# A change to a kernel

A Trainium2 kernel in raw Bass. Each change is traced through the code before it is run; then its result is given, and at the end why.

## The inputs

From the reference program:

~~~python
kernel_name = 'mk_vit_tower_d1_tok_img1024_r4_5ddfb6'
~~~

The reference program's inputs, by name, type and shape:

~~~text
x: float32 [128, 3, 224, 224]
L0_tok_W: float32 [256, 768]
L0_tok_b: float32 [256]
L0_attn_w_lqkv: float32 [128, 384]
L0_attn_b_lqkv: float32 [384]
L0_attn_w_gqkv: float32 [128, 384]
L0_attn_b_gqkv: float32 [384]
L0_attn_w_comp: float32 [1024, 256]
L0_attn_b_comp: float32 [256]
L0_attn_w_lproj: float32 [128, 128]
L0_attn_b_lproj: float32 [128]
L0_attn_w_gproj: float32 [128, 128]
L0_attn_b_gproj: float32 [128]
L0_attn_w_gate: float32 [256, 2]
L0_attn_b_gate: float32 [2]
L0_ffn_w_gate: float32 [1024, 256]
L0_ffn_w_up: float32 [1024, 256]
L0_ffn_w_down: float32 [256, 1024]
~~~

## The kernel

This version passes the check below. Parts that the changes do not touch are left out, as marked.

~~~python
from contextlib import ExitStack
import concourse.bass as bass
from concourse import mybir
F32 = mybir.dt.float32
BF16 = mybir.dt.bfloat16
I16 = mybir.dt.int16
ALU = mybir.AluOpType
ACT = mybir.ActivationFunctionType
AX_X = mybir.AxisListType.X
P = 128
IMAGES, CHANNELS, SIDE, PATCH = 128, 3, 224, 16
TOK = (SIDE // PATCH) ** 2
E = 256
LD = E // 2
KP = CHANNELS * PATCH * PATCH // P
HEADS, HD = 8, 16
R = 4
GI = 4
GT = GI * TOK
NG = IMAGES // GI
TP = 112
NT = GT // TP
# ... lines 23 to 28 left out
HALF = INNER // 2
NK = INNER // P
PARTS = 3
# ... lines 32 to 40 left out
OW = LD + 2
SLOTS = GI + 1
# ... lines 43 to 45 left out
PIECES = tuple(2 if s == GLOBAL else 3 for s in range(SLOTS))
D_BANKS = sum(PIECES)
BATCHES = ((0, 3), (3, NT))
EARLY = 3
EMBED_BANK = (4, 5, 6, 6, 5, 6, 6)
O_BANK = (0, 1, 0, 1, 0, 2, 3)
MOMENTS = 4
# ... lines 53 to 72 stand in the diff
def chunks(s):
    return 0 if s >= SLOTS else G_CHUNKS if s == GLOBAL else CHUNKS
def score_bank_uses():
    uses = [("c", 0, c) for c in range(CHUNKS)]
    for s in range(SLOTS):
# ... lines 78 to 80 left out
USE = {u: k for k, u in enumerate(score_bank_uses())}
S_BANKS = len(USE)
def build(nc, a, out):
    ctx = ExitStack()
    with ctx:
        def sb(name, shape, dt):
            return ctx.enter_context(nc.sbuf_tensor(name, shape, dt))
        def sem(name):
            return ctx.enter_context(nc.semaphore(name))
        w_tok = sb("w_tok", [P, KP, E], F32)
        b_tok = sb("b_tok", [TP, E], F32)
# ... lines 92 to 96 left out
        b_c = sb("b_c", [P, 1], F32)
        w_o = sb("w_o", [P, 2, OW], F32)
        w_gate = sb("w_gate", [P, 2, 2], F32)
# ... lines 100 to 105 stand in the diff
        w_mean = sb("w_mean", [P, 3], F32)
        w_scale = sb("w_scale", [P, 3], F32)
        w_inv = sb("w_inv", [P, 3], F32)
# ... lines 109 to 120 left out
        xt = sb("xt", [P, KP, GT], F32)
# ... lines 122 to 151 left out
        aot = sb("aot", [P, GT], F32)
        gaot = sb("gaot", [P, GT], F32)
        pr = sb("pr", [TP, NT, 2, OW], F32)
# ... lines 155 to 158 left out
        h2 = sb("h2", [TP, NT, E], F32)
# ... lines 160 to 170 left out
        sg = sb("sg", [TP, 2, HALF], F32)
        prod = sb("prod", [TP, 2, INNER], F32)
        pq = sb("pq", [TP, 4, 6], F32)
        p16 = sb("p16", [TP, 2, INNER], I16)
        ptt = sb("ptt", [P, 2, NK, TP], BF16)
        res = sb("res", [TP, 2, E], F32)
# ... lines 177 to 180 left out
        bank = [ctx.enter_context(nc.psum_tensor(f"bank{i}", [P, 512], F32)) for i in range(8)]
        S = {n: sem(n) for n in (*ONCE, *(n for names in EACH_GROUP.values() for n in names))}
# ... lines 183 to 207 left out
        def _(sp):
# ... lines 209 to 232 left out
            def feed_forward(g, more):
                for t in range(NT):
                    if more and t == 3:
                        spread_pair(g + 1, 0)
                    if more and t == 5:
                        spread_global(g + 1)
                    if more and t == 6:
                        spread_pair(g + 1, 1)
                    sp.wait_ge(S["res_ready"], at(g, NT, t + 1))
                    sp.dma_start(o_dram[g, t * TP:(t + 1) * TP, :], res[:, t % 2, :]
                                 ).then_inc(S[f"out{t % 2}"], 16)
# ... lines 244 to 253 left out
        def _(pe):
            for n in EACH_GROUP["tensor"]:
                pe.sem_inc(S[n], 1)
            mm = pe.matmul
            def setup():
                pe.wait_ge(S["consts"], PARTS)
                pe.wait_ge(S["ones_set"], 1)
                pe.wait_ge(S["w_in"], 16 * len(SETUP))
                for j in range(2):
                    m = mm(bank[0][:, 2 * j:2 * j + 2], w_ot[:, j, :], w_gate[:, j, :], start=True, stop=True)
                m.then_inc(S["wo_ps"], 1)
                pe.wait_ge(S["ocb"], 1)
                for j in range(2):
                    m = mm(bank[1][0:TP, 0:2], b_ocb[:, j, :], w_gate[:, j, :], start=(j == 0), stop=(j == 1))
                m.then_inc(S["bo_ps"], 1)
                for j in range(3):
                    pe.wait_ge(S["raw_sum"], j + 1)
                    mm(bank[1 + j][:, 0:1], ones[:, :], w_sum[:, j:j + 1], start=True, stop=True).then_inc(S["tot_ps"], 1)
            def embed(g, t):
                if t == 0:
                    pe.wait_ge(S["x_in"], at(g, 16, 16))
                else:
# ... lines 276 to 284 stand in the diff
                pe.wait_ge(S["ln1t_ready"], at(g, NT, t))
                for k in range(2):
                    m = pe.transpose(bank[7][:, k * TP:(k + 1) * TP], ln1[:, t % 2, k * P:(k + 1) * P],
                                     id_f[0:TP, 0:TP])
                m.then_inc(S["ln1t_ps"], 1)
            def project_qk(g, n):
                i, pair = n % 2, n // 2
                if n == 0:
                    pe.wait_ge(S["ln1t_ready"], at(g, NT, -(-PAIR // TP)))
                    pe.wait_ge(S["h_ready"], at(g, NT, NT))
                else:
                    pe.wait_ge(S["rest_ready"], at(g, 4, n))
                    if n == 2:
                        pe.wait_ge(S["gv_ready"], at(g, 1, 1))
                mm(bank[6][:, 0:PAIR], w_l[:, i * LD:(i + 1) * LD], ln1t[:, 0, pair * PAIR:(pair + 1) * PAIR],
                   start=True, stop=True).then_inc(S["qk_ps"], 1)
            def project_v(g, pair):
                if pair == 0:
                    pe.wait_ge(S["grest_ready"], at(g, 2, 2))
# ... lines 304 to 363 left out
            def turn_shifts(g, s):
                pe.wait_ge(S["mpart_ready"], at(g, SLOTS, s + 1))
# ... lines 366 to 373 left out
            def scores_t(g, s, j):
                if j == 0:
                    pe.wait_ge(S["s_read"], at(g, S_BANKS, USE["m", s] + 1))
                d = sum(PIECES[:s]) + j
                if d >= 2:
                    pe.wait_ge(S["exp_ready"], at(g, D_BANKS, d - 1))
# ... lines 380 to 386 stand in the diff
                if s == GLOBAL:
                    for p, b in enumerate(two):
                        mm(b[0:CP, 0:HEADS * CT], id_b[:, 0:CP], mask_gt[:, :, :].rearrange("p h c -> p (h c)"),
                           start=True, stop=False, skip_group_check=True)
                        c0 = (2 * j + p) * CT
                        for hd in range(HEADS):
                            o = b[0:CP, hd * CT:(hd + 1) * CT]
                            mm(o, gks[:, hd, c0:c0 + CP], gqs[:, hd, c0:c0 + CT], start=False, stop=False,
                               skip_group_check=True)
                            m = mm(o, pick[:, hd, 0:CP], mt[:, s % 2, j, CP * p:CP * p + CT],
                                   start=False, stop=True, skip_group_check=True)
                elif j < 2:
                    for i in range(4):
# ... lines 400 to 404 left out
                        mm(o, ks[:, hd, c0:c0 + K0], qs[:, hd, c0:c0 + TOK], start=False, stop=False,
                           skip_group_check=True)
                        m = mm(o, pick[:, hd, :], mt_row(s), start=False, stop=True, skip_group_check=True)
                else:
                    for hd in range(HEADS):
# ... lines 410 to 416 left out
                        m = mm(o, pick[:, hd, 0:K1], mt[:, s % 2, 1, 0:K1], start=False, stop=True,
                               skip_group_check=True)
# ... lines 419 to 461 left out
            def attention(g):
                for s in range(SLOTS):
# ... lines 464 to 479 left out
                    for j in range(3):
# ... lines 481 to 491 left out
                        if s == SLOTS - 1 and j < 2:
                            project_out(g, 0, 2 * j, 2 - j)
            def project_out(g, i, skip=0, count=NT):
                first, last = BATCHES[i]
                pe.wait_ge(S["aot_ready"], at(g, SLOTS, 3 if i == 0 else SLOTS))
# ... lines 497 to 505 stand in the diff
                turn_heads(g, SLOTS - 2)
                weigh(g, SLOTS - 1, 0)
                weigh(g, SLOTS - 1, 1)
                if more:
                    embed(g + 1, 0)
                turn_out(g, SLOTS - 1)
                if more:
                    embed(g + 1, 1)
                turn_heads(g, SLOTS - 1)
                turn_z(g, 0)
                project_out(g, 1)
                if more:
                    embed(g + 1, 2)
# ... lines 519 to 525 left out
            def up(g, t, half):
# ... lines 527 to 530 left out
                else:
                    pe.wait_ge(S["pr_ready"], at(g, NT, NT))
# ... lines 533 to 538 left out
            def turn_prod(g, t):
                pe.wait_ge(S["p16_ready"], at(g, NT, t + 1))
                if t:
                    pe.wait_ge(S["ptt_ready"], at(g, NT, t))
                b = bank[4][:, :].bitcast(BF16)
                for k in range(NK):
                    m = pe.transpose(b[:, k * TP:(k + 1) * TP], p16[:, t % 2, k * P:(k + 1) * P].bitcast(BF16),
                                     id_b[0:TP, 0:TP])
                m.then_inc(S["pt_ps"], 1)
# ... lines 548 to 554 stand in the diff
            def feed_forward(g, more):
                for t in range(NT):
                    carried = more and t + 2 < NT
                    up(g, t, 0)
                    if more and t == 0:
# ... lines 560 to 562 left out
                        embed(g + 1, EARLY)
# ... lines 564 to 566 left out
                    if t + 1 < NT and t != 2:
                        if more:
                            pe.wait_ge(S["ln1t_ready"], at(g + 1, NT, min(t + 2, NT)))
# ... lines 570 to 606 left out
                if more:
                    project_v(g + 1, 1)
                    for c in range(CHUNKS // 2, CHUNKS):
# ... lines 610 to 615 stand in the diff
                    turn_ln1(0, t - 1)
            turn_ln1(0, NT - 1)
            project_qk(0, 0)
# ... lines 619 to 625 left out
            pe.wait_ge(S["clipped"], 6)
            pe.wait_ge(S["bo_ready"], 1)
# ... lines 628 to 637 left out
        def _(act):
            for n in EACH_GROUP["scalar"]:
                act.sem_inc(S[n], 1)
            def ident(dst, src, bias=0.0, scale=1.0):
                return act.activation(dst, src, ACT.Identity, bias=bias, scale=scale)
            def setup():
                act.wait_ge(S["w_in"], 16 * len(SETUP))
                act.wait_ge(S["ones_set"], 1)
# ... lines 646 to 651 stand in the diff
                    act.wait_ge(S["v_ps"], at(g, 2, 0))
                act.copy(ln1t[:, :, t * TP:(t + 1) * TP],
                         bank[7][:, 0:2 * TP].rearrange("p (k c) -> p k c", k=2)).then_inc(S["ln1t_ready"], 1)
            def normalise1(g, t):
                act.wait_ge(S["nb1_ready"], at(g, NT, t + 1))
                act.wait_ge(S["ln1t_ps"], at(g, NT, t - 1) if t >= 1 else at(g, NT, 0))
                b = slice(t % MOMENTS, t % MOMENTS + 1)
                ident(ln1[:, t % 2, :], h[:, t, :], bias=nb1[:, b], scale=rs1[:, b]).then_inc(S["ln1_ready"], 1)
            def high_part(g, n):
# ... lines 661 to 663 left out
                ident(part[:, n, 0, :], bank[6][:, 0:PAIR], bias=b_l[:, n % 2:n % 2 + 1]).then_inc(S["hi_ready"], 1)
            def keep_values(g, pair):
                act.wait_ge(S["v_ps"], at(g, 2, pair + 1))
                if pair == 0:
                    act.wait_ge(S["av_ps"], at(g, SLOTS, 0))
                src = bank[7][:, :].rearrange("p (i j h d) -> p i j h d", i=2, j=2, h=HEADS)
                for i in range(2):
                    act.copy(va[:, 2 * pair + i, :, 0:HD], src[:, i, 0, :, :]).then_inc(S["v_ready"], 1)
# ... lines 672 to 675 left out
            def high_global(g):
# ... lines 677 to 682 left out
                act.copy(vg[:, :, :, 0:HD], bank[6][0:CP, :].rearrange("p (i h d) -> p i h d", i=GI, h=HEADS)
                         ).then_inc(S["gv_ready"], 1)
            def exps(g, s):
                if s >= 2:
                    act.wait_ge(S["av_ps"], at(g, SLOTS, s - 1))
                for j in range(PIECES[s]):
                    d = sum(PIECES[:s]) + j
                    act.wait_ge(S["st_ps"], at(g, D_BANKS, d + 1))
                    lo = 3 + 2 * (d % 2)
                    if s == GLOBAL:
                        for p in range(2):
                            c = (2 * j + p) * HEADS * CT
                            m = act.activation(pt0[0:CP, s % 2, :, :].rearrange("p h c -> p (h c)")[:, c:c + HEADS * CT],
                                               bank[lo + p][0:CP, 0:HEADS * CT], ACT.Exp, scale=HD ** -0.5)
                    elif j < 2:
                        for p in range(2):
                            hd = 4 * j + 2 * p
                            m = act.activation(pt0[:, s % 2, hd:hd + 2, :].rearrange("p h c -> p (h c)"),
                                               bank[lo + p][:, 0:PAIR], ACT.Exp, scale=HD ** -0.5)
                    else:
                        for p in range(2):
# ... lines 704 to 711 stand in the diff
                    act.wait_ge(S["tb_ps"], at(g, SLOTS, s - 1))
                act.copy(ots[:, s % 2, :, 0:TOK],
                         bank[7][:, 0:2 * TOK].rearrange("p (k c) -> p k c", k=2)).then_inc(S["ot_ready"], 1)
            def keep_heads(g, s):
                act.wait_ge(S["at_ps"], at(g, SLOTS, s + 1))
                if s == 0:
                    act.wait_ge(S["o_ps"], at(g, NT, 0))
                if s != GLOBAL:
                    m = ident(aot[:, image(s) * TOK:(image(s) + 1) * TOK], bank[2][:, 0:TOK], bias=b_l[:, 2:3])
# ... lines 721 to 724 left out
            def gate_exp(g, i):
                b = slice(*BATCHES[i])
                act.wait_ge(S["lcen_ready"], at(g, 2, i + 1))
                act.activation(lg[:, b, :], lg[:, b, :], ACT.Exp).then_inc(S["lexp_ready"], 1)
            def attention(g):
                for s in range(SLOTS + 1):
                    if s >= 2:
                        keep_heads(g, s - 2)
                    if s >= 1:
# ... lines 734 to 744 stand in the diff
                    act.wait_ge(S["up_ps"], at(g, 2 * NT, 2 * t - 2))
                act.copy(zt[:, t % 2, :, :],
                         bank[7][:, :].bitcast(I16)[:, 512:512 + 2 * TP].rearrange("p (k c) -> p k c", k=2)
                         ).then_inc(S["zt_ready"], 1)
            def silu(g, t, half):
                n = 2 * t + half
                act.wait_ge(S["up_ps"], at(g, 2 * NT, n + 1))
                if half == 0 and t in (BATCHES[0][0], BATCHES[1][0]):
                    act.wait_ge(S["au_ready"], at(g, 2, 1 if t == 0 else 2))
                act.wait_ge(S["prod_ready"], at(g, 2 * NT, n - 1) if n >= 1 else at(g, 2 * NT, 0))
                act.activation(sg[:, half, :], bank[2 * half][0:TP, :], ACT.Silu,
                               scale=au[:, 0, t:t + 1]).then_inc(S["sg_ready"], 1)
            def quantise(g, t):
                act.wait_ge(S["pf_ready"], at(g, NT, t + 1))
                if t >= 2:
                    act.wait_ge(S["pt_ps"], at(g, NT, t - 1))
                act.activation(p16[:, t % 2, :], prod[:, t % 2, :], ACT.Copy,
                               scale=pq[:, t % 4, 3:4]).then_inc(S["p16_ready"], 1)
            def quantise_ln2(g, t):
# ... lines 764 to 767 left out
                act.activation(z16[:, t % 2, :], y2[:, t, :], ACT.Copy, scale=zq[:, 3, t:t + 1]
                               ).then_inc(S["z_ready"], 1)
            def normalise2(g, t):
                if t in (BATCHES[0][0], BATCHES[1][0]):
                    act.wait_ge(S["nb2_ready"], at(g, 2, 1 if t == 0 else 2))
                if t == 0:
# ... lines 774 to 784 stand in the diff
                        silu(g, t, 1)
                        keep_ln1t(g + 1, 0)
                        keep_ln1t(g + 1, 1)
# ... lines 788 to 790 left out
                    elif t + 1 < NT:
                        keep_z(g, t + 1)
                    if t != 2 and not (more and t == 0):
                        silu(g, t, 1)
                    if t == 1:
                        for n in range(*BATCHES[1]):
                            normalise2(g, n)
                    if more and t + 2 < NT:
# ... lines 799 to 804 stand in the diff
                        high_global(g + 1)
# ... lines 806 to 813 stand in the diff
                    if more and t + 2 < NT:
                        keep_ln1t(g + 1, t + 2)
                    if more and t == 3:
                        high_part(g + 1, 1)
                    if more and t == 4:
# ... lines 819 to 831 stand in the diff
            high_global(0)
            high_part(0, 2)
            high_part(0, 3)
            keep_values(0, 0)
# ... lines 836 to 843 stand in the diff
            for n in EACH_GROUP["vector"]:
                dve.sem_inc(S[n], 1)
            def tt(o, x0, x1, op):
                return dve.tensor_tensor(o, x0, x1, op)
            def ts(o, x0, s1, s2, op0, op1=None):
                return dve.tensor_scalar(o, x0, s1, s2, op0, op1) if op1 is not None else \
                    dve.tensor_scalar(o, x0, s1, s2, op0)
            def setup():
                dve.memset(ones[:, :], 1.0).then_inc(S["ones_set"], 1)
                dve.wait_ge(S["w_in"], 16 * len(SETUP))
                dve.wait_ge(S["wo_ps"], 1)
                dve.tensor_copy(w_o[:, :, LD:OW], bank[0][:, 0:4].rearrange("p (j c) -> p j c", j=2)
                                ).then_inc(S["wo_ready"], 1)
# ... lines 857 to 862 stand in the diff
                    dve.wait_ge(S["ffw_in"], 16 * (j + 1))
                    dve.tensor_reduce(w_sum[:, j:j + 1], w_raw, AX_X, ALU.add,
                                      apply_absolute_value=True).then_inc(S["raw_sum"], 1)
                    dve.wait_ge(S["tot_ps"], j + 1)
                    ts(w_mean[:, j:j + 1], bank[1 + j][:, 0:1], 1.0 / (E * INNER), 1e-5, ALU.mult, ALU.max
                       ).then_inc(S["scaled"], 1)
                    dve.wait_ge(S["scaled"], 3 * j + 1)
                    dve.reciprocal(w_scale[:, j:j + 1], w_mean[:, j:j + 1]).then_inc(S["scaled"], 1)
                    dve.wait_ge(S["scaled"], 3 * j + 2)
                    dve.reciprocal(w_inv[:, j:j + 1], w_scale[:, j:j + 1]).then_inc(S["scaled"], 1)
                    ts(w_raw, w_raw, w_scale[:, j:j + 1], 1.0, ALU.mult, ALU.min).then_inc(S["clipped"], 1)
                    dve.wait_ge(S["clipped"], 2 * j + 1)
                    ts(w_cl, w_raw, -1.0, None, ALU.max).then_inc(S["raw_free"], 1)
# ... lines 876 to 884 stand in the diff
            def moments1(g, t):
                dve.wait_ge(S["stats1a"], at(g, NT, t + 1))
                if t >= MOMENTS:
                    dve.wait_ge(S["ln1_ready"], at(g, NT, t - MOMENTS + 1))
                dve.memset(spare[:, t % MOMENTS:t % MOMENTS + 1], 0.0)
                dve.bn_aggr(mv1[:, t % MOMENTS, :], stat1[:, t % MOMENTS, :]).then_inc(S["stats1"], 1)
            def rest_part(g, n):
                dve.wait_ge(S["hi_ready"], at(g, 4, n + 1))
                if n >= 2:
                    dve.wait_ge(S["low_ready"], at(g, 4, n - 1))
                dve.scalar_tensor_tensor(rest[:, n % 2, :], bank[6][:, 0:PAIR], b_l[:, n % 2:n % 2 + 1],
                                         part[:, n, 0, :], ALU.add, ALU.subtract).then_inc(S["rest_ready"], 1)
            def rest_global(g):
                dve.wait_ge(S["ghi_ready"], at(g, 1, 1))
                for i in range(2):
                    dve.scalar_tensor_tensor(grest[:, i, :], bank[7][:, i * 256:i * 256 + GC], b_g[:, i:i + 1],
                                             gpart[:, i, 0, :], ALU.add, ALU.subtract).then_inc(S["grest_ready"], 1)
                for i in range(2):
                    dve.wait_ge(S["grest_ready"], at(g, 2, i + 1))
                    dve.tensor_copy(gpart[:, i, 1, :], grest[:, i, :]).then_inc(S["gmid_ready"], 1)
            def negated_max(g, s, c):
# ... lines 906 to 910 left out
                src = bank[k % 2]
# ... lines 912 to 918 left out
                dve.tensor_reduce(o, i, AX_X, ALU.max, negate=True).then_inc(S["s_read"], 1)
            def keep_shifts(g, s):
# ... lines 921 to 925 left out
                dve.tensor_copy(mt[0:PARTS * HEADS, s % 2, :, :].rearrange("p j c -> p (j c)")[:, 0:n],
                                bank[k % 2][0:PARTS * HEADS, 0:P].bitcast(BF16)[:, 0:n]).then_inc(S["s_read"], 1)
            def divide(g, s):
                dve.wait_ge(S["tb_ps"], at(g, SLOTS, s + 1))
                if s >= 2:
                    dve.wait_ge(S["at_ps"], at(g, SLOTS, s - 1))
                src = bank[2][:, :].rearrange("p (j h c) -> p j h c", j=2, h=HEADS)
                dve.reciprocal(rden[:, :, :], src[:, :, :, HD]).then_inc(S["rden_ready"], 1)
                dve.wait_ge(S["rden_ready"], at(g, SLOTS, s + 1))
                for j in range(2):
                    m = tt(ao[:, s % 2, j, :].rearrange("p (h d) -> p h d", h=HEADS), src[:, j, :, 0:HD],
                           rden[:, j, :].unsqueeze(2).to_broadcast([P, HEADS, HD]), ALU.mult)
                m.then_inc(S["ao_ready"], 1)
# ... lines 939 to 948 stand in the diff
                tt(lmax[:, b], lg[:, b, 0], lg[:, b, 1], ALU.max).then_inc(S["lmax_ready"], 1)
                dve.wait_ge(S["lmax_ready"], at(g, 2, i + 1))
                tt(lg[:, b, :], lg[:, b, :], lmax[:, b].unsqueeze(2).to_broadcast([TP, last - first, 2]), ALU.subtract
                   ).then_inc(S["lcen_ready"], 1)
            def gated_sum(g, i):
                first, last = BATCHES[i]
                b = slice(first, last)
                dve.wait_ge(S["lexp_ready"], at(g, 2, i + 1))
                tt(lsum[:, b], lg[:, b, 0], lg[:, b, 1], ALU.add).then_inc(S["lsum_ready"], 1)
                dve.wait_ge(S["lsum_ready"], at(g, 2, i + 1))
                dve.reciprocal(lmax[:, b], lsum[:, b]).then_inc(S["lrec_ready"], 1)
                dve.wait_ge(S["lrec_ready"], at(g, 2, i + 1))
# ... lines 961 to 966 stand in the diff
                                                     h[:, t, j * LD:(j + 1) * LD], ALU.mult, ALU.add)
                    m.then_inc(S["h2_ready"], 1)
                for t in range(first, last):
                    dve.wait_ge(S["h2_ready"], at(g, NT, t + 1))
                    dve.bn_stats(stat2[:, t, :], h2[:, t, :]).then_inc(S["stats2a"], 1)
                dve.wait_ge(S["stats2a"], at(g, NT, last))
                dve.memset(spare[:, MOMENTS:], 0.0)
                for t in range(first, last):
                    m = dve.bn_aggr(mv2[:, t, :], stat2[:, t, :])
                m.then_inc(S["stats2"], 1)
            def scales2(g, i):
                first, last = BATCHES[i]
# ... lines 979 to 983 left out
                dve.wait_ge(S["ymax_ready"], at(g, NT, last))
# ... lines 985 to 987 left out
                ts(au[:, 0, b], zq[:, 1, b], w_inv[0:TP, 0:1], 1.0 / QMAX, ALU.mult, ALU.mult)
                ts(au[:, 1, b], zq[:, 1, b], w_inv[0:TP, 1:2], 1.0 / QMAX, ALU.mult, ALU.mult).then_inc(S["au_ready"], 1)
                dve.wait_ge(S["yscale_ready"], at(g, 2, i + 1))
                dve.tensor_scalar(zq[:, 3, b], zq[:, 2, b], QMAX, None, ALU.mult).then_inc(S["yinv_ready"], 1)
            def product(g, t, half):
                n = 2 * t + half
                dve.wait_ge(S["sg_ready"], at(g, 2 * NT, n + 1))
                if t >= 2 and half == 0:
# ... lines 996 to 1035 stand in the diff
                    for c in range(min(ahead, 2)):
                        negated_max(g, s + 1, c)
                    keep_shifts(g, s)
                    for c in range(2, ahead - 1):
                        negated_max(g, s + 1, c)
                    if s == SLOTS - 1:
# ... lines 1042 to 1045 left out
                        negated_max(g, s + 1, ahead - 1)
            def finish_attention(g, more):
                gated_sum(g, 0)
                divide(g, SLOTS - 1)
# ... lines 1050 to 1061 stand in the diff
                for t in range(NT):
                    product(g, t, 0)
# ... lines 1064 to 1074 stand in the diff
                        rest_global(g + 1)
                    if more and t == 6:
# ... lines 1077 to 1087 stand in the diff
                keep_prod_t(g, NT - 1)
# ... lines 1089 to 1099 stand in the diff
            rest_part(0, 0)
            rest_part(0, 1)
            rest_global(0)
# ... lines 1103 to 1106 left out
            with dve.Fori(0, NG - 1) as g:
# ... lines 1108 to 1114 left out
        def _(pool):
# ... lines 1116 to 1153 left out
            def layernorm_factors(var, mean, ve, nm, rs, nb, names, g, per, t):
                n = var.shape[1]
                add, neg, rstd, done = names
# ... lines 1157 to 1163 left out
            def factors1(g, t):
                b = slice(t % MOMENTS, t % MOMENTS + 1)
                pool.wait_ge(S["stats1"], at(g, NT, t + 1))
                if t >= MOMENTS:
                    pool.wait_ge(S["ln1_ready"], at(g, NT, t - MOMENTS + 1))
                layernorm_factors(mv1[:, b, 1], mv1[:, b, 0], ve1[:, b], nm1[:, b], rs1[:, b], nb1[:, b],
                                  ("ve1_ready", "nm1_ready", "rstd1", "nb1_ready"), g, NT, t)
            def factors2(g, i):
                b = slice(*BATCHES[i])
                pool.wait_ge(S["stats2"], at(g, 2, i + 1))
                pool.wait_ge(S["y2_ready"], at(g, NT, 0))
                layernorm_factors(mv2[:, b, 1], mv2[:, b, 0], ve2[:, b], nm2[:, b], rs2[:, b], nb2[:, b],
                                  ("ve2_ready", "nm2_ready", "rstd2", "nb2_ready"), g, 2, i)
            def low_part(g, n):
                pool.wait_ge(S["rest_ready"], at(g, 4, n + 1))
                pool.tensor_tensor(part[:, n, 1, :], rest[:, n % 2, :], zero[:, 0, 0:1].to_broadcast([P, PAIR]), ALU.add
                                   ).then_inc(S["mid_ready"], 1)
                pool.wait_ge(S["mid_ready"], at(g, 4, n + 1))
                pool.tensor_tensor(part[:, n, 2, :], rest[:, n % 2, :], part[:, n, 1, :], ALU.subtract
                                   ).then_inc(S["low_ready"], 1)
            def split_shifts(g, s):
                b = s % 2
                c = chunks(s)
                pool.wait_ge(S["s_read"], at(g, S_BANKS, USE["c", s, c - 1] + 1))
                if s >= 2:
                    pool.wait_ge(S["s_ps"], at(g, S_BANKS, USE["m", s - 2] + 1))
                hi, mid, low = (mpart[:, b, :, i, :] for i in range(PARTS))
                pool.tensor_tensor(hi, nmax[:, b, :, :], zero[:, :, :], ALU.add).then_inc(S["mhi_ready"], 1)
                pool.wait_ge(S["mhi_ready"], at(g, SLOTS, s + 1))
                pool.tensor_tensor(nrest[:, b, :, :], nmax[:, b, :, :], hi, ALU.subtract).then_inc(S["mrest_ready"], 1)
                pool.wait_ge(S["mrest_ready"], at(g, SLOTS, s + 1))
                pool.tensor_tensor(mid, nrest[:, b, :, :], zero[:, :, :], ALU.add).then_inc(S["mmid_ready"], 1)
                pool.wait_ge(S["mmid_ready"], at(g, SLOTS, s + 1))
                pool.tensor_tensor(low, nrest[:, b, :, :], mid, ALU.subtract).then_inc(S["mpart_ready"], 1)
            def low_global(g):
                for i in range(2):
# ... lines 1200 to 1229 stand in the diff
        return np.asarray(inputs[name])
    def rows(m):
        return np.ascontiguousarray(m.reshape(-1, P, m.shape[1]).transpose(1, 0, 2))
# ... lines 1233 to 1237 left out
    x = arr("x").reshape(NG, GI, CHANNELS, n, PATCH, n, PATCH)
# ... lines 1239 to 1276 left out
~~~

## The check

Each version is built for the chip and then run in the instruction-level simulator with its race detector on. The run must end, and the outputs must be finite and agree with the reference within bounds. A version can fail by a data race, a semaphore race, a deadlock, NaN or inf, wrong values, a read of memory that it has not written, or a refusal by the build. The simulator fills memory that was never written with NaN and refuses most reads of bytes that still belong to an earlier tile. The race detector takes semaphore waits and drains, with what follows from them, as order. Queue order serves between TensorE's matmuls and transposes, except in the row-tile case below; on another engine it does not order a compute instruction's write after an earlier compute instruction's read, whatever the distance. It also counts as data races, when nothing orders them, two engines on one PSUM bank and 32-partition quadrant, reads included; two matmuls from different row tiles of one tiling mode into one bank and quadrant; and two Pool instructions in which different Q7 cores both read or both write the same 16 partitions, the cores being counted from each operand's start partition. A wait on an engine's compute instruction covers its earlier compute instructions. Most reads of SBUF or PSUM bytes last written under another tensor's name are refused, padding included.

## Change 1, to the kernel above

~~~diff
--- before.py
+++ after.py
@@ -53,20 +53,20 @@
 MM_ROWS = P
 def at(g, per, n):
     return g * per + n + 1
-ONCE = """w_in ffw_in raw_free raw_sum tot_ps scaled clipped wo_ps wo_ready bo_ps bo_a bo_ready ocb ones_set
+ONCE = """w_in ffw_in raw_free raw_sum tot_ps scaled clipped wo_ps wo_ready bo_ps bo_a bo_ready bias_hi bias_rest bias_mid bias_ready ocb ones_set
     filled consts""".split()
 EACH_GROUP = {
     "sync": "x_in stk0 stk1 stkg out0 out1".split(),
     "tensor": """tok_ps ln1t_ps qk_ps v_ps comp_ps gqk_ps gv_ps s_ps st_ps av_ps tb_ps at_ps o_ps z_ps up_ps
         pt_ps dn_ps""".split(),
-    "scalar": """ln1_ready ln1t_ready hi_ready v_ready cg_ready ghi_ready gv_ready exp_ready ot_ready
+    "scalar": """h_ready pr_ready dn_read ln1_ready ln1t_ready hi_ready v_ready cg_ready ghi_ready gv_ready exp_ready ot_ready
         aot_ready lexp_ready y2_ready z_ready zt_ready sg_ready p16_ready""".split(),
-    "vector": """h_ready stats1a stats1 rest_ready grest_ready gmid_ready s_read rden_ready
-        ao_ready pr_ready lg_ready lmax_ready lcen_ready lsum_ready lrec_ready gw_ready h2_ready stats2a
+    "vector": """stats1a stats1 rest_ready grest_ready gmid_ready s_read rden_ready
+        ao_ready lg_ready lmax_ready lcen_ready lsum_ready lrec_ready gw_ready h2_ready stats2a
         stats2 ymax_ready yclip_ready yscale_ready au_ready yinv_ready prod_ready pmax_ready
-        pclip_ready pscale_ready pinv_ready pf_ready ptt_ready res_ready""".split(),
+        pclip_ready pscale_ready pinv_ready pf_ready ptt_ready""".split(),
     "gpsimd": """ve1_ready nm1_ready rstd1 nb1_ready mid_ready low_ready glow_ready mhi_ready mrest_ready mmid_ready
-        mpart_ready ve2_ready nm2_ready rstd2 nb2_ready""".split(),
+        mpart_ready res_ready ve2_ready nm2_ready rstd2 nb2_ready""".split(),
 }
 def image(s):
     return s if s < GLOBAL else s - 1
@@ -100,6 +100,9 @@
         b_gate = sb("b_gate", [TP, 2], F32)
         b_oc = sb("b_oc", [P, 2], F32)
         b_o = sb("b_o", [TP, 2, OW], F32)
+        bt_parts = sb("bt_parts", [PARTS * 32, E], BF16)
+        bo_parts = sb("bo_parts", [PARTS * 32, 2 * OW], BF16)
+        add_bias = sb("add_bias", [PARTS * 32, TP], BF16)
         w_up = sb("w_up", [P, 2, 2 * INNER], BF16)
         w_dn = sb("w_dn", [P, NK, E], BF16)
         w_sum = sb("w_sum", [P, 3], F32)
@@ -276,9 +279,10 @@
                     before = [n for n in range(t) if EMBED_BANK[n] == EMBED_BANK[t]]
                     if before:
                         pe.wait_ge(S["h_ready"], at(g, NT, before[-1] + 1))
+                o = bank[EMBED_BANK[t]][0:TP, 0:E]
+                mm(o, add_bias[:, :], bt_parts[:, :], start=True, stop=False)
                 for k in range(KP):
-                    m = mm(bank[EMBED_BANK[t]][0:TP, 0:E], xt[:, k, t * TP:(t + 1) * TP], w_tok[:, k, :],
-                           start=(k == 0), stop=(k == KP - 1))
+                    m = mm(o, xt[:, k, t * TP:(t + 1) * TP], w_tok[:, k, :], start=False, stop=(k == KP - 1))
                 m.then_inc(S["tok_ps"], 1)
             def turn_ln1(g, t):
                 pe.wait_ge(S["ln1_ready"], at(g, NT, t + 1))
@@ -380,7 +384,7 @@
                 elif d == 0:
                     pe.wait_ge(S["ptt_ready"], at(g, NT, 0))
                 else:
-                    pe.wait_ge(S["res_ready"], at(g, NT, 0))
+                    pe.wait_ge(S["dn_read"], at(g, NT, 0))
                     pe.wait_ge(S["rest_ready"], at(g, 4, 4))
                 two = bank[3 + 2 * (d % 2):5 + 2 * (d % 2)]
                 c0 = image(s) * TOK
@@ -497,9 +501,12 @@
                 for t in range(first + skip, min(first + skip + count, last)):
                     if 2 <= t < 5:
                         pe.wait_ge(S["pr_ready"], at(g, NT, t - 1))
+                    mm(bank[O_BANK[t]][0:TP, :].rearrange("p (j c) -> p j c", j=2)[:, :, 0:OW], add_bias[:, :],
+                       bo_parts[:, :].rearrange("p (j c) -> p j c", j=2), start=True, stop=False,
+                       skip_group_check=True)
                     for j, src in enumerate((aot, gaot)):
                         m = mm(bank[O_BANK[t]][0:TP, j * 256:j * 256 + OW], src[:, t * TP:(t + 1) * TP],
-                               w_o[:, j, :], start=True, stop=True)
+                               w_o[:, j, :], start=False, stop=True, skip_group_check=True)
                     m.then_inc(S["o_ps"], 1)
             def finish_attention(g, more):
                 may_weigh(g, SLOTS - 1)
@@ -548,7 +555,7 @@
             def down(g, t):
                 pe.wait_ge(S["ptt_ready"], at(g, NT, t + 1))
                 if t:
-                    pe.wait_ge(S["res_ready"], at(g, NT, t))
+                    pe.wait_ge(S["dn_read"], at(g, NT, t))
                 for k in range(NK):
                     m = mm(bank[5][0:TP, 0:E], ptt[:, t % 2, k, :], w_dn[:, k, :], start=(k == 0), stop=(k == NK - 1))
                 m.then_inc(S["dn_ps"], 1)
@@ -610,6 +617,7 @@
                         score_chunk(g + 1, 0, c)
                 down(g, NT - 1)
             setup()
+            pe.wait_ge(S["bias_ready"], 2 * PARTS)
             for t in range(NT):
                 embed(0, t)
                 if t:
@@ -646,6 +654,23 @@
                 for j in range(2):
                     m = act.activation(b_ocb[:, j, :], ones[:, 0:TP], ACT.Copy, scale=b_oc[:, j:j + 1])
                 m.then_inc(S["ocb"], 1)
+            def keep_h(g, t, again=True):
+                act.wait_ge(S["tok_ps"], at(g, NT, t + 1))
+                if again:
+                    act.wait_ge(S["h2_ready"], at(g, NT, t + 1 - NT))
+                act.copy(h[:, t, :], bank[EMBED_BANK[t]][0:TP, 0:E]).then_inc(S["h_ready"], 1)
+            def keep_projections(g, t):
+                act.wait_ge(S["o_ps"], at(g, NT, t + 1))
+                act.copy(pr[:, t, :, :], bank[O_BANK[t]][0:TP, :].rearrange("p (j c) -> p j c", j=2)[:, :, 0:OW]
+                         ).then_inc(S["pr_ready"], 1)
+            def scale_down(g, t):
+                b = t % 2
+                act.wait_ge(S["dn_ps"], at(g, NT, t + 1))
+                act.wait_ge(S["pinv_ready"], at(g, NT, t + 1))
+                n = 4 if b == 0 else 3
+                act.wait_ge(S[f"out{b}"], at(g, 16 * n, 16 * (t // 2)))
+                act.activation(res[:, b, :], bank[5][0:TP, 0:E], ACT.Copy, scale=pq[:, t % 4, 5:6]
+                               ).then_inc(S["dn_read"], 1)
             def keep_ln1t(g, t):
                 act.wait_ge(S["ln1t_ps"], at(g, NT, t + 1))
                 if t == 0:
@@ -704,8 +729,11 @@
                             m = act.activation(pt1[:, s % 2, 4 * p:4 * p + 4, :].rearrange("p h c -> p (h c)"),
                                                bank[lo + p][0:K1, 0:4 * K1], ACT.Exp, scale=HD ** -0.5)
                     m.then_inc(S["exp_ready"], 1)
-                    if s == SLOTS - 1 and j == 1:
-                        gate_exp(g, 0)
+                    if s == SLOTS - 1:
+                        for t in ((0, 1), (2,), ())[j]:
+                            keep_projections(g, t)
+                        if j == 2:
+                            gate_exp(g, 0)
             def keep_out(g, s):
                 act.wait_ge(S["av_ps"], at(g, SLOTS, s + 1))
                 if s >= 2:
@@ -734,11 +762,24 @@
                         keep_out(g, s - 1)
                     if s < SLOTS:
                         exps(g, s)
+            def finish_attention(g, more):
                 for t in range(*BATCHES[0]):
                     normalise2(g, t)
+                if more:
+                    keep_h(g + 1, 0)
                 keep_heads(g, SLOTS - 1)
                 quantise_ln2(g, 0)
                 quantise_ln2(g, 1)
+                if more:
+                    keep_h(g + 1, 1)
+                keep_z(g, 0)
+                for t in range(*BATCHES[1]):
+                    keep_projections(g, t)
+                if more:
+                    normalise1(g + 1, 0)
+                    keep_h(g + 1, 2)
+                    normalise1(g + 1, 1)
+                gate_exp(g, 1)
             def keep_z(g, t):
                 act.wait_ge(S["z_ps"], at(g, NT, t + 1))
                 if t >= 2:
@@ -774,11 +815,6 @@
                     act.wait_ge(S["z_ready"], at(g, NT, 0))
                 ident(y2[:, t, :], h2[:, t, :], bias=nb2[:, t:t + 1], scale=rs2[:, t:t + 1]).then_inc(S["y2_ready"], 1)
             def feed_forward(g, more):
-                keep_z(g, 0)
-                if more:
-                    normalise1(g + 1, 0)
-                    normalise1(g + 1, 1)
-                gate_exp(g, 1)
                 for t in range(NT):
                     silu(g, t, 0)
                     if more and t == 0:
@@ -799,6 +835,10 @@
                         normalise1(g + 1, t + 2)
                     if t + 2 < NT and t not in (1, 2):
                         quantise_ln2(g, t + 2)
+                    if t:
+                        quantise(g, t - 1)
+                    if more and t + EARLY < NT:
+                        keep_h(g + 1, t + EARLY)
                     if more and t == 3:
                         high_part(g + 1, 0)
                     if more and t == 5:
@@ -806,8 +846,8 @@
                     if more and t == 6:
                         high_part(g + 1, 3)
                         keep_values(g + 1, 0)
-                    if t:
-                        quantise(g, t - 1)
+                    if t >= 2:
+                        scale_down(g, t - 2)
                     if t == 2:
                         keep_z(g, t + 1)
                         quantise_ln2(g, t + 2)
@@ -819,13 +859,19 @@
                         keep_compressed(g + 1)
                     if more and t == 5:
                         high_part(g + 1, 2)
+                scale_down(g, NT - 2)
                 quantise(g, NT - 1)
                 if more:
                     keep_values(g + 1, 1)
+                scale_down(g, NT - 1)
             setup()
             for t in range(NT):
-                normalise1(0, t)
-                keep_ln1t(0, t)
+                keep_h(0, t, again=False)
+                if t:
+                    normalise1(0, t - 1)
+                    keep_ln1t(0, t - 1)
+            normalise1(0, NT - 1)
+            keep_ln1t(0, NT - 1)
             high_part(0, 0)
             high_part(0, 1)
             keep_compressed(0)
@@ -836,8 +882,10 @@
             keep_values(0, 1)
             with act.Fori(0, NG - 1) as g:
                 attention(g)
+                finish_attention(g, True)
                 feed_forward(g, True)
             attention(NG - 1)
+            finish_attention(NG - 1, False)
             feed_forward(NG - 1, False)
         @block.vector
         def _(dve):
@@ -857,6 +905,28 @@
                 dve.wait_ge(S["bo_ps"], 1)
                 tt(b_o[:, 0, LD:OW], bank[1][0:TP, 0:2], b_gate[:, :], ALU.add).then_inc(S["bo_a"], 1)
                 dve.memset(b_o[:, 1, LD:OW], 0.0).then_inc(S["bo_ready"], 1)
+                dve.memset(add_bias[:, :], 0.0).then_inc(S["bias_hi"], 1)
+                dve.wait_ge(S["bias_hi"], 1)
+                for n in range(PARTS):
+                    m = dve.memset(add_bias[32 * n:32 * n + 1, :], 1.0)
+                dve.wait_ge(S["bo_ready"], 1)
+                dve.wait_ge(S["bo_a"], 1)
+                left = aot[0:PARTS * 32, 0:2 * OW]
+                mid = sg[0:PARTS * 32, 0, :].bitcast(BF16)[:, 0:2 * OW]
+                for i, (src, parts, width) in enumerate(((b_tok[0:PARTS * 32, :], bt_parts, E),
+                                                         (b_o[0:PARTS * 32, :, :].rearrange("p j c -> p (j c)"),
+                                                          bo_parts, 2 * OW))):
+                    lo, md = left[:, 0:width], mid[:, 0:width]
+                    dve.tensor_copy(parts[:, :], src).then_inc(S["bias_hi"], 1)
+                    dve.wait_ge(S["bias_hi"], i + 2)
+                    if i:
+                        dve.wait_ge(S["bias_ready"], PARTS)
+                    tt(lo, src, parts[:, :], ALU.subtract).then_inc(S["bias_rest"], 1)
+                    dve.wait_ge(S["bias_rest"], i + 1)
+                    dve.tensor_copy(md, lo).then_inc(S["bias_mid"], 1)
+                    dve.wait_ge(S["bias_mid"], i + 1)
+                    dve.tensor_copy(parts[32:64, :], md[32:64, :]).then_inc(S["bias_ready"], 1)
+                    tt(parts[64:96, :], lo[64:96, :], md[64:96, :], ALU.subtract).then_inc(S["bias_ready"], 2)
             def ternary_weights():
                 dst = (w_up[:, :, 0:INNER], w_up[:, :, INNER:], w_dn[:, :, :].rearrange("p c e -> p (c e)"))
                 for j in range(3):
@@ -876,9 +946,6 @@
                     dve.wait_ge(S["raw_free"], j + 1)
                     cl = w_cl if j == 2 else w_cl.rearrange("p (k c) -> p k c", k=2)
                     dve.tensor_copy(dst[j], cl).then_inc(S["clipped"], 1)
-            def keep_h(g, t):
-                dve.wait_ge(S["tok_ps"], at(g, NT, t + 1))
-                tt(h[:, t, :], bank[EMBED_BANK[t]][0:TP, 0:E], b_tok[:, :], ALU.add).then_inc(S["h_ready"], 1)
             def stats1(g, t):
                 dve.wait_ge(S["h_ready"], at(g, NT, t + 1))
                 dve.bn_stats(stat1[:, t % MOMENTS, :], h[:, t, :]).then_inc(S["stats1a"], 1)
@@ -939,10 +1006,6 @@
             def gate_logits(g, i):
                 first, last = BATCHES[i]
                 b = slice(first, last)
-                for t in range(first, last):
-                    dve.wait_ge(S["o_ps"], at(g, NT, t + 1))
-                    tt(pr[:, t, :, :], bank[O_BANK[t]][0:TP, :].rearrange("p (j c) -> p j c", j=2)[:, :, 0:OW],
-                       b_o[:, :, :], ALU.add).then_inc(S["pr_ready"], 1)
                 dve.wait_ge(S["pr_ready"], at(g, NT, last))
                 tt(lg[:, b, :], pr[:, b, 0, LD:OW], pr[:, b, 1, LD:OW], ALU.add).then_inc(S["lg_ready"], 1)
                 dve.wait_ge(S["lg_ready"], at(g, 2, i + 1))
@@ -961,6 +1024,8 @@
                 tt(gw[:, b, :], lg[:, b, :], lmax[:, b].unsqueeze(2).to_broadcast([TP, last - first, 2]), ALU.mult
                    ).then_inc(S["gw_ready"], 1)
                 dve.wait_ge(S["gw_ready"], at(g, 2, i + 1))
+                if i == 0:
+                    dve.wait_ge(S["res_ready"], at(g, NT, 0))
                 for t in range(first, last):
                     for j in range(2):
                         m = dve.scalar_tensor_tensor(h2[:, t, j * LD:(j + 1) * LD], pr[:, t, j, 0:LD], gw[:, t, j:j + 1],
@@ -996,40 +1061,26 @@
                     dve.wait_ge(S["p16_ready"], at(g, NT, t - 1))
                 tt(prod[:, t % 2, half * HALF:(half + 1) * HALF], bank[2 * half + 1][0:TP, :], sg[:, half, :], ALU.mult
                    ).then_inc(S["prod_ready"], 1)
-            def scale_product(g, t, carried):
+            def scale_product(g, t):
                 b = t % 4
                 dve.wait_ge(S["prod_ready"], at(g, 2 * NT, 2 * t + 2))
                 dve.tensor_reduce(pq[:, b, 0:1], prod[:, t % 2, :], AX_X, ALU.max, apply_absolute_value=True
                                   ).then_inc(S["pmax_ready"], 1)
-                if carried is not None:
-                    keep_h(carried, t + EARLY)
                 dve.wait_ge(S["pmax_ready"], at(g, NT, t + 1))
                 dve.tensor_scalar(pq[:, b, 1:2], pq[:, b, 0:1], au[:, 1, t:t + 1], 1e-5, ALU.mult, ALU.max
                                   ).then_inc(S["pclip_ready"], 1)
-                if carried is not None:
-                    stats1(carried, t + EARLY)
                 dve.wait_ge(S["pclip_ready"], at(g, NT, t + 1))
                 dve.reciprocal(pq[:, b, 2:3], pq[:, b, 1:2]).then_inc(S["pscale_ready"], 1)
                 ts(pq[:, b, 5:6], w_inv[0:TP, 2:3], pq[:, b, 1:2], 1.0 / QMAX, ALU.mult, ALU.mult
                    ).then_inc(S["pinv_ready"], 1)
                 dve.wait_ge(S["pscale_ready"], at(g, NT, t + 1))
                 ts(pq[:, b, 3:4], pq[:, b, 2:3], QMAX, au[:, 1, t:t + 1], ALU.mult, ALU.mult).then_inc(S["pf_ready"], 1)
-                if carried is not None:
-                    moments1(carried, t + EARLY)
             def keep_prod_t(g, t):
                 dve.wait_ge(S["pt_ps"], at(g, NT, t + 1))
                 if t >= 2:
                     dve.wait_ge(S["dn_ps"], at(g, NT, t - 1))
                 dve.tensor_copy(ptt[:, t % 2, :, :].rearrange("p k c -> p (k c)"),
                                 bank[4][:, :].bitcast(I16)[:, 0:NK * TP]).then_inc(S["ptt_ready"], 1)
-            def result(g, t):
-                b = t % 2
-                dve.wait_ge(S["dn_ps"], at(g, NT, t + 1))
-                dve.wait_ge(S["pinv_ready"], at(g, NT, t + 1))
-                n = 4 if b == 0 else 3
-                dve.wait_ge(S[f"out{b}"], at(g, 16 * n, 16 * (t // 2)))
-                dve.scalar_tensor_tensor(res[:, b, :], bank[5][0:TP, 0:E], pq[:, t % 4, 5:6], h2[:, t, :],
-                                         ALU.mult, ALU.add).then_inc(S["res_ready"], 1)
             def attention(g):
                 for s in range(SLOTS):
                     ahead = chunks(s + 1)
@@ -1050,12 +1101,10 @@
                 scales2(g, 0)
                 if more:
                     for t in range(2):
-                        keep_h(g + 1, t)
                         stats1(g + 1, t)
                         moments1(g + 1, t)
                 gate_logits(g, 1)
                 if more:
-                    keep_h(g + 1, 2)
                     stats1(g + 1, 2)
                     moments1(g + 1, 2)
             def feed_forward(g, more):
@@ -1064,11 +1113,9 @@
                     product(g, t, 1)
                     if t == 0:
                         gated_sum(g, 1)
-                    scale_product(g, t, g + 1 if more and t + EARLY < NT else None)
+                    scale_product(g, t)
                     if t == 1:
                         scales2(g, 1)
-                    if t >= 2:
-                        result(g, t - 2)
                     if more and t == 3:
                         rest_part(g + 1, 0)
                     if more and t == 5:
@@ -1077,11 +1124,13 @@
                         rest_part(g + 1, 3)
                     if t:
                         keep_prod_t(g, t - 1)
+                    if more and t + EARLY < NT:
+                        stats1(g + 1, t + EARLY)
+                        moments1(g + 1, t + EARLY)
                     if more and t == 3:
                         rest_part(g + 1, 1)
                     if more and t == 5:
                         rest_part(g + 1, 2)
-                result(g, NT - 2)
                 if more:
                     for c in range(CHUNKS // 2):
                         negated_max(g + 1, 0, c)
@@ -1089,11 +1138,9 @@
                 if more:
                     for c in range(CHUNKS // 2, CHUNKS):
                         negated_max(g + 1, 0, c)
-                result(g, NT - 1)
             setup()
             ternary_weights()
             for t in range(NT):
-                keep_h(0, t)
                 stats1(0, t)
                 moments1(0, t)
             dve.wait_ge(S["clipped"], 6)
@@ -1200,30 +1247,47 @@
                     pool.wait_ge(S["gmid_ready"], at(g, 2, i + 1))
                     pool.tensor_tensor(gpart[:, i, 2, :], grest[:, i, :], gpart[:, i, 1, :], ALU.subtract
                                        ).then_inc(S["glow_ready"], 1)
-            def low_parts(g):
-                low_part(g, 0)
-                low_part(g, 1)
-                low_global(g)
-                low_part(g, 2)
-                low_part(g, 3)
+            def add_residual(g, t):
+                pool.wait_ge(S["dn_read"], at(g, NT, t + 1))
+                pool.tensor_tensor(res[:, t % 2, :], res[:, t % 2, :], h2[:, t, :], ALU.add
+                                   ).then_inc(S["res_ready"], 1)
+            def feed_forward(g, more):
+                factors2(g, 1)
+                for t in range(NT):
+                    if more and t + EARLY < NT:
+                        factors1(g + 1, t + EARLY)
+                    if more and t == 3:
+                        low_part(g + 1, 0)
+                    if t >= 2:
+                        add_residual(g, t - 2)
+                    if more and t == 3:
+                        low_part(g + 1, 1)
+                    if more and t == 5:
+                        low_global(g + 1)
+                        low_part(g + 1, 2)
+                    if more and t == 6:
+                        low_part(g + 1, 3)
+                add_residual(g, NT - 2)
+                add_residual(g, NT - 1)
             setup()
             for t in range(NT):
                 factors1(0, t)
-            low_parts(0)
+            low_part(0, 0)
+            low_part(0, 1)
+            low_global(0)
+            low_part(0, 2)
+            low_part(0, 3)
             with pool.Fori(0, NG - 1) as g:
                 for s in range(SLOTS):
                     split_shifts(g, s)
                 factors2(g, 0)
                 for t in range(EARLY):
                     factors1(g + 1, t)
-                factors2(g, 1)
-                for t in range(EARLY, NT):
-                    factors1(g + 1, t)
-                low_parts(g + 1)
+                feed_forward(g, True)
             for s in range(SLOTS):
                 split_shifts(NG - 1, s)
             factors2(NG - 1, 0)
-            factors2(NG - 1, 1)
+            feed_forward(NG - 1, False)
 def launch_arrays(inputs):
     import numpy as np
     def arr(name):
~~~

### Trace

1. The diff, in order.
 - Semaphore lists: four `bias_*` names; `h_ready`, `pr_ready`, `dn_read` go to scalar, `res_ready` to gpsimd.
 - Three BF16 SBUF tensors on 96 partitions: `bt_parts`, `bo_parts`, `add_bias`.
 - `embed` and `project_out` open each PSUM group with a bias matmul.
 - `scores_t` and `down` wait on `dn_read`; PE waits `bias_ready` 6.
 - ACT gains `keep_h`, `keep_projections`, `scale_down`, `finish_attention`; `gate_exp(g, 0)` moves to j == 2.
 - DVE builds the bias parts, loses `keep_h`, the `pr` evacuation and `result`, and gains a `res_ready` wait.
 - Pool gains `add_residual` and interleaves its work with the feed-forward loop.

2. Bias setup: is any scratch byte raced or unwritten? `add_bias` is zeroed, `bias_hi` 1 is waited, then rows 0, 32 and 64 become 1.0. For i=0 the copy raises `bias_hi` to 2, the subtraction raises `bias_rest` to 1, the copy raises `bias_mid` to 1, and the two tail writes raise `bias_ready` by 1 and 2, to 3. For i=1, `wait_ge(S["bias_ready"], PARTS)` precedes rewriting `lo`, and `md` comes after that. The final count is 6 = 2*PARTS. `b_o` is covered by `bo_a` and `bo_ready`, and the loads by `w_in`. All 96 rows of both parts tensors are written and finite, with starts 0, 32 and 64. Closed. The scratch in `aot` and `sg` is overwritten by ACT only after PE work that follows `bias_ready`.

3. Does the bias sum correctly? Rows 0, 32 and 64 hold high, middle and low BF16 parts of one bias; ones in those rows and zeros elsewhere give their sum, near fp32. Logit columns are included, since the `b_o` row spans 2*OW = 260.

4. PSUM flags. In `embed`, the bias matmul starts the bank and six K=128 matmuls add. In `project_out`, its output covers columns 0:130 and 256:386, exactly the regions of both later `start=False` matmuls. M = 112 in all, so the same four quadrants are touched. The Trainium skill's PSUM page says `first_mm` clears the whole bank over the written quadrants and that later matmuls add where bits are set. K=96 does not fit a 64-row tile, so it takes the full-height tile like K=128. Closed.

5. `setup` deadlock? PE emits `bo_ps` before its `raw_sum` waits; DVE does the bias before `ternary_weights`. PE reaches `wait_ge(bias_ready, 6)` later. No cycle.

6. ACT `keep_h(g+1, t)`: does it overwrite `h` too early? The wait is `at(g+1, NT, t+1-NT)` = `at(g, NT, t+1)`, which is h2 tile t of group g. For t=0..2 this is batch 0. For t=3 it is `gated_sum(g, 1)` on DVE at loop 0, needing `silu(0,1)`, which ACT issues before `keep_h(3)`. `gate_exp(g, 1)` is earlier too. No cycle.

7. Projections. At the last slot ACT reads tiles 0 and 1 after piece 0, and 2 after piece 1. PE writes tile 2 into bank 0 only after `pr_ready` for tile 0. Tiles 3 and 4 wait for tiles 1 and 2. DVE waits `pr_ready` before the logits. `gate_exp(g, 0)` follows all three. `up` keeps its `pr_ready` NT wait. Closed.

8. `finish_attention` cycle? ACT: normalise2, `keep_h` 0, `keep_heads`, two quantise, `keep_h` 1, `keep_z` 0, projections 3..6, normalise1 0, `keep_h` 2, normalise1 1, `gate_exp` 1. PE: embed 0, turn_out, embed 1, turn_heads, turn_z 0, project_out 1, embed 2. DVE does `scales2`, stats 0 and 1, then logits 1. Each wait points to earlier work. Closed.

9. Result path. `scale_down` waits `dn_ps`, `pinv_ready` and the store semaphore, then writes `res[:, b]`. Pool waits `dn_read`, adds h2 in SBUF and raises `res_ready`, which the store awaits. The next group's h2 write waits `at(g, NT, 0)`, all residuals of the previous group. `pq[:, t % 4, 5:6]` is rewritten at t+4 after `sg_ready` of t+4, an ACT instruction issued after `scale_down(t)`. Closed.

10. Removed DVE waits on `dn_ps`: is `ptt` slot 0 rewritten too early by `keep_prod_t(g+1, 0)`? It waits `pt_ps` of g+1, and that PE transpose follows `down(g, 6)`. Closed.

11. Bank 5 is shared by embed tiles 1 and 4 and `down`. Tile 1: `p16_ready` of tile 0 comes from ACT after `keep_h(g+1, 1)`, so `down(g, 0)` is behind it. Tile 4: could `down(g, 0)` overwrite it before ACT reads it? Formerly DVE read tile 4 at t=1 before `keep_prod_t(g, 0)`. Now ACT runs `quantise(g, 0)` and then `keep_h(g+1, 4)`, and DVE's `stats1` 4 follows `keep_prod_t`. The `ptt_ready` wait therefore no longer orders it, and `down(g, 0)` has no other wait at t=0. PE's earlier waits decide. `carried` with t+2 matches ACT's `normalise1(g+1, t+2)`; a turn of ln1 tile 4 at t=2 waits `ln1_ready` 5, behind `keep_h(4)`. ACT wants `dn_ps` 0 only at t=2, after normalise1 4. The PE loop body that places `down` is left out, so this stays open.

12. Bank 4: tile 0 is read before `quantise(g, 0)`, hence before `turn_prod`. Bank 6: `project_qk` n=0 keeps its `h_ready` NT wait. ACT reads tile 6 at t=3 before `high_part` 0. Closed.

13. Statistics ring: `stats1(g+1, 4)` rewrites slot 0 after `h_ready` 5, which follows ACT's normalise1 0, itself after `bn_aggr` of slot 0. Closed. In the first group, ACT's `keep_h` t and normalise1 t-1 match PE's embed t and turn t-1.

14. Pool order. At t=3, `low_part` 0, residual 1, `low_part` 1. `rest_part` 2 on DVE at t=5 needs `low_ready` 1, and `rest_part` 3 needs 2; both come from t=3. ACT's `scale_down` at t=2 precedes the late `silu(2,1)`, but `down(g, 0)` needs nothing from that silu. No cycle shows.

15. Forecast: the printed lines hold together. The riskiest access is ACT's tile 4 read in bank 5 against `down(g, 0)`. A race there is the main alternative.

Verdict before the run: it passes the check (chance of passing: 70 in 100).

### Result

The version passed the check.

## Why change 1 passed

A near version deadlocked:

~~~text
DeadlockException: Deadlock detected!
simulate(): machine quiescent with 11 timeline(s) still parked — deadlock:
  Core 0: ACT waits for PE, PE waits for ACT.
  The program has branches, so an instruction said to be still to come may never run.
  Core 0: ACT is stuck at I-2811 (Activation, kernel.py:650): qk_ps (Sem128) is 5 and must be >= 6. PE I-1330 (Matmult, kernel.py:303) would add 1, but PE is stuck at it; 3 more instructions would add to it.
[cut]
~~~

From that version to this one:

~~~diff
--- before.py
+++ after.py
@@ -836,4 +836,8 @@
                     if t + 2 < NT and t not in (1, 2):
                         quantise_ln2(g, t + 2)
+                    if t:
+                        quantise(g, t - 1)
+                    if more and t + EARLY < NT:
+                        keep_h(g + 1, t + EARLY)
                     if more and t == 3:
                         high_part(g + 1, 0)
@@ -845,11 +849,7 @@
                     if t >= 2:
                         scale_down(g, t - 2)
-                    if t:
-                        quantise(g, t - 1)
                     if t == 2:
                         keep_z(g, t + 1)
                         quantise_ln2(g, t + 2)
-                    if more and t + EARLY < NT:
-                        keep_h(g + 1, t + EARLY)
                     if more and t + 2 < NT:
                         keep_ln1t(g + 1, t + 2)
~~~

The place most easily broken is trip t = 3 of ACT's `feed_forward`. `high_part(g + 1, 0)` waits for `qk_ps`, which PE raises in `project_qk`. That matmul first waits `pe.wait_ge(S["h_ready"], at(g, NT, NT))`, meaning all seven tiles of `h`. Change 1 makes ACT itself the producer of `h_ready`, so ACT must copy tile 6 before it waits. The line that keeps this right is `keep_h(g + 1, t + EARLY)` (3 + 3 = 6), placed ahead of `high_part(g + 1, 0)`.

In the near version that call stood after `high_part` and `scale_down`. Its message fits: `qk_ps` is 5 and must be >= 6, which is `at(1, 4, 1)`, so ACT is in `high_part(1, 0)`; PE is stuck at the matmul that would add the 1. The cut message does not name PE's semaphore. Likely it is `h_ready`, at 14 after tiles 0 to 5 against the required 15; the `ln1t_ready` wait asks only four tiles, and `keep_ln1t` of tile 3 ran at t = 1. Each engine then waits for the other.

The deciding rule is order within one engine: the Trainium skill's PSUM page says that ScalarE's queue is strict FIFO, so a wait cannot stand before the increment it depends on. Before the change DVE raised `h_ready`, so ACT's order there could not close this cycle.

On a chip. No chip run of this version is shown, and a pass in the simulator leaves that open.

The trace in hindsight. Step 12 decided it: "ACT reads tile 6 at t=3 before `high_part` 0" beside the kept `h_ready` wait. It treats this as a bank 6 question and does not say that the reverse order deadlocks.

Step 14 is false in "`scale_down` at t=2 precedes the late `silu(2,1)`": every line after `scale_down` in that trip is printed, and none is a silu.

Step 11 left bank 5, tile 4 against `down(g, 0)`, open on left-out PE lines; the run settles that the simulator saw no race there, while the ordering wait remains unprinted. Step 2's cover of the `b_tok` load by `w_in` rested on the unprinted `SETUP` list.

To carry over. When an evacuation moves to another engine, check each wait on that engine that depends, through a second engine, on the moved increment: the increment must be issued before that wait, here `keep_h` of tile 6 before `high_part(g + 1, 0)`.
